# Accumulation flags of the matmuls that move edge records into bucket slots in PSUM

A Trainium2 kernel in Tile, reviewed for correctness before it was run.

## The reference

~~~python
import numpy as np
import jax
import jax.numpy as jnp
def _softmax(x, axis=-1):
    return jax.nn.softmax(x, axis=axis)
def _gelu(x):
    return jax.nn.gelu(x, approximate=True)
def _silu(x):
    return jax.nn.silu(x)
def _sigmoid(x):
    return jax.nn.sigmoid(x)
def _layernorm(x, axis=-1, eps=1e-05):
    m = jnp.mean(x, axis=axis, keepdims=True)
    v = jnp.var(x, axis=axis, keepdims=True)
    return (x - m) / jnp.sqrt(v + eps)
def _scatter_add(tgt, idx, src, axis=0):
    return tgt.at[idx].add(src)
def _segment_sum(src, seg, n):
    return jax.ops.segment_sum(src, seg, n)
kernel_name = 'mk_gnn_preln_d1_gnn_r8_5a7bb6'
def setup_inputs(seed: int=0):
    np.random.seed(seed)
    _w = jnp.asarray
    def _rec_inputs():
        import jax
        import jax.numpy as jnp
        _gk = jax.random.key(seed)
        x = 0.0001712 + 1 * jax.random.normal(jax.random.fold_in(_gk, 1), (12500, 16), jnp.float32)
        src = jax.random.randint(jax.random.fold_in(_gk, 2), (400000,), 0, 12500, jnp.int32)
        dst = jax.random.randint(jax.random.fold_in(_gk, 3), (400000,), 0, 12500, jnp.int32)
        _o = jnp.argsort(dst, stable=True)
        src = src[_o]
        dst = dst[_o]
        edge_attr_8 = 0.000714719 + 1.00021 * jax.random.normal(jax.random.fold_in(_gk, 11), (400000, 8), jnp.float32)
        return (x, src, dst, edge_attr_8)
    x, src, dst, edge_attr_8 = _rec_inputs()
    def _L0_gnn_setup():
        import jax, jax.numpy as jnp
        import numpy as np
        N_NODES = 6250
        N_EDGES = 50000
        D = 16
        E_FEAT = 8
        N_LAYERS = 3
        BN_EPS = 1e-05
        def _nnconv(x, src, dst, edge_attr, ew, eb, rw, rb):
            W = (edge_attr @ ew + eb).reshape(edge_attr.shape[0], x.shape[1], rw.shape[1])
            xj = x[src]
            msg = jnp.einsum('ei,eio->eo', xj, W)
            agg = jax.ops.segment_sum(msg, dst, num_segments=x.shape[0])
            return agg + x @ rw + rb
        def _batchnorm(x, gamma, beta):
            mean = jnp.mean(x, axis=0)
            var = jnp.mean(jnp.square(x - mean), axis=0)
            return (x - mean) * jax.lax.rsqrt(var + BN_EPS) * gamma + beta
        key = jax.random.key(seed)
        ks = jax.random.split(key, 12)
        x = jax.random.normal(ks[0], (N_NODES, D), dtype=jnp.float32)
        edge_index = jax.random.randint(ks[1], (2, N_EDGES), 0, N_NODES, dtype=jnp.int64)
        edge_attr = jax.random.normal(ks[2], (N_EDGES, E_FEAT), dtype=jnp.float32)
        s = 0.1
        edge_w = jax.random.normal(ks[3], (N_LAYERS, E_FEAT, D * D), dtype=jnp.float32) * s
        edge_b = jax.random.normal(ks[4], (N_LAYERS, D * D), dtype=jnp.float32) * s
        root_w = jax.random.normal(ks[5], (N_LAYERS, D, D), dtype=jnp.float32) * s
        root_b = jax.random.normal(ks[6], (N_LAYERS, D), dtype=jnp.float32) * s
        bn_gamma = jnp.ones((N_LAYERS - 1, D), dtype=jnp.float32)
        bn_beta = jnp.zeros((N_LAYERS - 1, D), dtype=jnp.float32)
        pred_w = jax.random.normal(ks[7], (D, D), dtype=jnp.float32) * s
        pred_b = jax.random.normal(ks[8], (D,), dtype=jnp.float32) * s
        return {'x': x, 'edge_index': edge_index, 'edge_attr': edge_attr, 'edge_w': edge_w, 'edge_b': edge_b, 'root_w': root_w, 'root_b': root_b, 'bn_gamma': bn_gamma, 'bn_beta': bn_beta, 'pred_w': pred_w, 'pred_b': pred_b}
    _L0_gnn_all = _L0_gnn_setup()
    _L0_gnn_in = {k: v for k, v in _L0_gnn_all.items() if k in ('edge_w', 'edge_b', 'root_w', 'root_b', 'bn_gamma', 'bn_beta', 'pred_w', 'pred_b')}
    del _L0_gnn_all
    return {'x': x, 'src': src, 'dst': dst, 'edge_attr_8': edge_attr_8, 'L0_gnn_edge_w': _L0_gnn_in['edge_w'], 'L0_gnn_edge_b': _L0_gnn_in['edge_b'], 'L0_gnn_root_w': _L0_gnn_in['root_w'], 'L0_gnn_root_b': _L0_gnn_in['root_b'], 'L0_gnn_bn_gamma': _L0_gnn_in['bn_gamma'], 'L0_gnn_bn_beta': _L0_gnn_in['bn_beta'], 'L0_gnn_pred_w': _L0_gnn_in['pred_w'], 'L0_gnn_pred_b': _L0_gnn_in['pred_b']}
def reference(x, src, dst, edge_attr_8, L0_gnn_edge_w, L0_gnn_edge_b, L0_gnn_root_w, L0_gnn_root_b, L0_gnn_bn_gamma, L0_gnn_bn_beta, L0_gnn_pred_w, L0_gnn_pred_b):
    import jax
    import jax.numpy as jnp
    def _L0_gnn_ref(x, edge_index, edge_attr, edge_w, edge_b, root_w, root_b, bn_gamma, bn_beta, pred_w, pred_b):
        import jax, jax.numpy as jnp
        import numpy as np
        N_NODES = 6250
        N_EDGES = 50000
        D = 16
        E_FEAT = 8
        N_LAYERS = 3
        BN_EPS = 1e-05
        def _nnconv(x, src, dst, edge_attr, ew, eb, rw, rb):
            W = (edge_attr @ ew + eb).reshape(edge_attr.shape[0], x.shape[1], rw.shape[1])
            xj = x[src]
            msg = jnp.einsum('ei,eio->eo', xj, W)
            agg = jax.ops.segment_sum(msg, dst, num_segments=x.shape[0])
            return agg + x @ rw + rb
        def _batchnorm(x, gamma, beta):
            mean = jnp.mean(x, axis=0)
            var = jnp.mean(jnp.square(x - mean), axis=0)
            return (x - mean) * jax.lax.rsqrt(var + BN_EPS) * gamma + beta
        src, dst = (edge_index[0], edge_index[1])
        h = x
        for i in range(N_LAYERS - 1):
            h = _nnconv(h, src, dst, edge_attr, edge_w[i], edge_b[i], root_w[i], root_b[i])
            h = _batchnorm(h, bn_gamma[i], bn_beta[i])
            h = jax.nn.relu(h)
        h = _nnconv(h, src, dst, edge_attr, edge_w[-1], edge_b[-1], root_w[-1], root_b[-1])
        h = jax.nn.relu(h)
        return h @ pred_w + pred_b
    edge_index = jnp.stack([src, dst])
    h = jnp.maximum(_layernorm(x, axis=-1), 0.0)
    x = x + _L0_gnn_ref(h, edge_index, edge_attr_8, L0_gnn_edge_w, L0_gnn_edge_b, L0_gnn_root_w, L0_gnn_root_b, L0_gnn_bn_gamma, L0_gnn_bn_beta, L0_gnn_pred_w, L0_gnn_pred_b)
    return x
_drawn_inputs = setup_inputs
def setup_inputs(seed=0):
    import zlib
    import numpy as np
    out = dict(_drawn_inputs(seed))
    spreads = {'L0_gnn_bn_gamma': (1.0, 0.2), 'L0_gnn_bn_beta': (0.0, 0.1)}
    factors = {'L0_gnn_root_b': 7.314}
    for name, (base, spread) in spreads.items():
        noise = np.random.default_rng([zlib.crc32(name.encode()), seed]).standard_normal(out[name].shape)
        drawn = base * np.exp(spread * noise) if base else spread * noise
        out[name] = jnp.asarray(drawn.astype(out[name].dtype))
    for name, factor in factors.items():
        out[name] = (out[name] * factor).astype(out[name].dtype)
    return out
~~~

## The kernel before

This version gave wrong values:

~~~text
output 0 (12500, 16): relative error 1.384e-01 (under 2e-2 is asked for); farthest at (1626, 3): -0.7079188823699951 for 2.3191027641296387
~~~

~~~python
from contextlib import ExitStack
import concourse.bass as bass
import concourse.tile as tile
from concourse import mybir
from concourse.bass import ds
from concourse.masks import make_identity
from concourse._compat import with_exitstack
FP = mybir.dt.float32
BF = mybir.dt.bfloat16
F16 = mybir.dt.float16
F8 = mybir.dt.float8e4
I32 = mybir.dt.int32
AF = mybir.ActivationFunctionType
ALU = mybir.AluOpType
AX = mybir.AxisListType
DVE = mybir.EngineType.DVE
PSUM = bass.MemoryType.PSUM
DRAM = bass.MemoryType.DRAM
P = 128
TU = 14
W = 64
BP = 125
CB = 4
QB = 3
NBKT = 33
NT = NBKT + 1
NH = 17
BH, BL = 4, 9
REC = 28
PG_STEP = 7
GROUPS = 85
CHUNK = 9
BAD = 1000.0
MAGIC = 12582912.0
IN_RANGE = "worked out from dst, whose entries are node numbers"
@with_exitstack
def kernel_body(
    ctx: ExitStack,
    tc: tile.TileContext,
    x: bass.AP,
    src: bass.AP,
    dst: bass.AP,
    edge_attr: bass.AP,
    edge_w: bass.AP,
    edge_b: bass.AP,
    root_w: bass.AP,
    root_b: bass.AP,
    bn_gamma: bass.AP,
    bn_beta: bass.AP,
    pred_w: bass.AP,
    pred_b: bass.AP,
    out: bass.AP,
):
    nc = tc.nc
    N, D = x.shape
    E, F = edge_attr.shape
    L = edge_w.shape[0]
    FD = F * D
    NC = N // BP
    NB = NC // CB
    EPS = 1e-5
    UE = P * TU
    NBU = 2 * GROUPS
    E0 = NBU * UE
    NPU = (E - E0) // UE
    TAIL = (E - E0 - NPU * UE) // P
    NU = NBU + NPU + (1 if TAIL else 0)
    assert N == BP * CB * NB and FD == P and NC == QB * NBKT + 1
    assert E == E0 + NPU * UE + TAIL * P and 4 * BH * W <= 1024
    const = ctx.enter_context(tc.tile_pool(name="const", bufs=1))
    dram = ctx.enter_context(tc.tile_pool(name="dram", bufs=1, space=DRAM))
    ident = const.tile([P, P], FP, name="ident")
    make_identity(nc, ident)
    def iota(name, shape, pattern, dtype, base=0, mult=0):
        t = const.tile(shape, dtype, name=name)
        nc.gpsimd.iota(t, pattern=pattern, base=base, channel_multiplier=mult,
                       allow_small_or_imprecise_dtypes=True)
        return t
    win = iota("win", [P, W], [[1, W]], FP)
    win1 = iota("win1", [P, W], [[1, W]], FP, base=1)
    bkts = iota("bkts", [P, NBKT], [[1, NBKT]], BF)
    codes = iota("codes", [P, BH * W], [[1, BH * W]], BF)
    digits = iota("digits", [P, BL, 2], [[1, BL], [0, 2]], BF)
    lanes = iota("lanes", [P, QB], [[P, QB]], FP, mult=1)
    firsts = iota("firsts", [P, BH * BL], [[P * QB, BH * BL]], FP)
    tri = const.tile([P, P], BF, name="tri")
    ones = const.tile([P, P], BF, name="ones")
    above = const.tile([P, P], BF, name="above")
    hT = const.tile([D, N + W], FP, name="hT")
    nodes = hT[:, :N].rearrange("d (p c) -> d p c", c=NC)
    nc.vector.memset(hT[:, N:], 0.0)
    h3 = const.tile([BP, NC, 3, D], BF, name="h3")
    srcs = const.tile([P, NPU * TU + TAIL], I32, name="srcs")
    rel = const.tile([P, NPU * TU + TAIL], FP, name="rel")
    base1 = const.tile([P, NU], FP, name="base1")
    wide = const.tile([P, NU], FP, name="wide")
    badu = const.tile([P, NBU], FP, name="badu")
    miscs = const.tile([P, GROUPS], I32, name="miscs")
    ctrl = const.tile([P, 2 * NU + 2], I32, name="ctrl")
    base_of, more_of, turns_of = 0, NU, 2 * NU
    ew = const.tile([FD, L, D], FP, name="ew")
    eb = const.tile([D, L, D], FP, name="eb")
    rw = const.tile([D, L, D], FP, name="rw")
    rb = const.tile([D, L], FP, name="rb")
    gamma = const.tile([D, L - 1], FP, name="gamma")
    beta = const.tile([D, L - 1], FP, name="beta")
    pw = const.tile([D, D], FP, name="pw")
    pb = const.tile([P, D], FP, name="pb")
    tables = [dram.tile([N, D], FP, name=f"table{i}") for i in range(L)]
    halves = [(0, NH, NH), (NH, NT, NT - NH - 1)]
    sel_d = [[dram.tile([BP, QB, n, P], F8, name=f"sel{g}_{k}")
              for k, (_, _, n) in enumerate(halves)] for g in range(GROUPS)]
    seg_d = [dram.tile([P, NT, W], FP, name=f"seg{g}") for g in range(GROUPS)]
    attr_d = [dram.tile([P, NT, F], FP, name=f"attr{g}") for g in range(GROUPS)]
    v_d = [dram.tile([NBKT, P], F16, name=f"v{g}") for g in range(GROUPS)]
    x_rows = x.rearrange("(p c) d -> p c d", c=NC)
    out_rows = out.rearrange("(p c) d -> p c d", c=NC)
    def units_of(a, name):
        whole = a[:(E - TAIL * P)] if len(a.shape) == 1 else a[:(E - TAIL * P), :]
        tail = a[(E - TAIL * P):] if len(a.shape) == 1 else a[(E - TAIL * P):, :]
        if len(a.shape) == 1:
            return (whole.rearrange("(u p t) -> p u t", p=P, t=TU),
                    tail.rearrange("(p t) -> p t", p=P) if TAIL else None)
        return (whole.rearrange("(u p t) f -> p u (t f)", p=P, t=TU),
                tail.rearrange("(p t) f -> p (t f)", p=P) if TAIL else None)
    src_u, src_tail = units_of(src, "src")
    dst_u, dst_tail = units_of(dst, "dst")
    ea_u, ea_tail = units_of(edge_attr, "ea")
    def root(ps, layer, b):
        block = nodes[:, :, b * CB:(b + 1) * CB]
        pr = ps.tile([D, BP * CB], FP, name="pr", tag="pr")
        nc.tensor.matmul(pr, rw[:, layer, :], block, start=True, stop=True)
        nc.scalar.activation(block, pr.rearrange("d (p c) -> d p c", c=CB), AF.Identity,
                             bias=rb[:, layer:layer + 1])
    def split(rows, pool, c0, c1):
        r = rows[:, c0:c1, :]
        rest = pool.tile([BP, c1 - c0, D], FP, name="rest")
        for k in range(2):
            nc.scalar.copy(h3[:, c0:c1, k, :], r)
            nc.vector.tensor_sub(rest, r, h3[:, c0:c1, k, :])
            r = rest
        nc.vector.tensor_copy(h3[:, c0:c1, 2, :], rest)
    with tc.tile_pool(name="first", bufs=1) as first, \
            tc.tile_pool(name="psf", bufs=2, space=PSUM) as psf:
        dsts = first.tile([P, NU, TU], I32, name="dsts")
        whole = NBU + NPU
        cut = whole // 2
        nc.sync.dma_start(dsts[:, :cut, :], dst_u[:, :cut, :])
        nc.scalar.dma_start(dsts[:, cut:whole, :], dst_u[:, cut:, :])
        if TAIL:
            nc.sync.dma_start(dsts[:, whole, :TAIL], dst_tail)
        xt = first.tile([BP, NC, D], FP, name="xt")
        nc.sync.dma_start(xt, x_rows)
        nc.sync.dma_start(srcs[:, :NPU * TU].rearrange("p (u t) -> p u t", t=TU),
                          src_u[:, NBU:, :])
        if TAIL:
            nc.sync.dma_start(srcs[:, NPU * TU:], src_tail)
        with nc.allow_non_contiguous_dma(reason="small weights"):
            nc.scalar.dma_start(rw, root_w.rearrange("l i o -> i l o"))
            nc.scalar.dma_start(rb, root_b.rearrange("l o -> o l"))
            nc.scalar.dma_start(ew, edge_w.rearrange("l f (i o) -> (f i) l o", o=D))
            nc.scalar.dma_start(eb, edge_b.rearrange("l (i o) -> i l o", o=D))
            nc.scalar.dma_start(gamma, bn_gamma.rearrange("l o -> o l"))
            nc.scalar.dma_start(beta, bn_beta.rearrange("l o -> o l"))
            nc.scalar.dma_start(pw, pred_w)
            nc.scalar.dma_start(pb, pred_b.rearrange("(a o) -> a o", a=1).broadcast_to([P, D]))
        nc.vector.memset(ones, 1.0)
        nc.gpsimd.affine_select(out=above, in_=ones, pattern=[[1, P]], base=0,
                                channel_multiplier=-1, compare_op=ALU.is_gt, fill=0.0)
        nc.vector.scalar_tensor_tensor(tri, ident, -4096.0, above, ALU.mult, ALU.add)
        to = first.tile([P, NU, TU], FP, name="to")
        nc.vector.tensor_copy(to[:, :whole, :], dsts[:, :whole, :])
        ends = first.tile([P, 2, NU], FP, name="ends")
        if TAIL:
            nc.vector.tensor_copy(to[:, whole, :TAIL], dsts[:, whole, :TAIL])
        for k, op in ((0, ALU.min), (1, ALU.max)):
            nc.vector.tensor_reduce(ends[:, k, :whole], to[:, :whole, :], AX.X, op)
            if TAIL:
                nc.vector.tensor_reduce(ends[:, k, whole:], to[:, whole:, :TAIL], AX.X, op)
        for u0 in range(0, NU, P):
            n = min(P, NU - u0)
            cols = first.tile([n, 2], FP, name="cols", tag="cols")
            for k, op in ((0, ALU.min), (1, ALU.max)):
                pe = psf.tile([n, P], FP, name="pe", tag="pt")
                nc.tensor.transpose(pe, ends[:, k, u0:u0 + n], ident)
                nc.vector.tensor_reduce(cols[:, k:k + 1], pe, AX.X, op)
            span = first.tile([n, 1], I32, name="span", tag="span")
            nc.vector.tensor_sub(span, cols[:, 1:2], cols[:, 0:1])
            nc.vector.tensor_single_scalar(span, span, W.bit_length() - 1,
                                           ALU.arith_shift_right)
            nc.vector.tensor_copy(cols[:, 1:2], span)
            for k, to_all in ((0, base1), (1, wide)):
                pc = psf.tile([P, n], FP, name="pc", tag="pt")
                nc.tensor.matmul(pc, cols[:, k:k + 1].to_broadcast([n, P]), ident[:n, :n],
                                 start=True, stop=True)
                nc.vector.tensor_copy(to_all[:, u0:u0 + n], pc)
        nc.vector.tensor_copy(ctrl[:, base_of:base_of + NU], base1)
        nc.vector.tensor_copy(ctrl[:, more_of + NBU:more_of + NU], wide[:, NBU:])
        nc.vector.tensor_sub(
            rel[:, :NPU * TU].rearrange("p (u t) -> p u t", t=TU), to[:, NBU:whole, :],
            base1[:, NBU:whole].unsqueeze(2).to_broadcast([P, NPU, TU]))
        if TAIL:
            nc.vector.tensor_sub(rel[:, NPU * TU:], to[:, whole, :TAIL],
                                 base1[:, whole:].to_broadcast([P, TAIL]))
        nc.vector.tensor_scalar_add(base1, base1, -1.0)
        stat = first.tile([BP, NC], FP, name="stat")
        rstd = first.tile([BP, NC], FP, name="rstd")
        sq = first.tile([BP, NC, D], FP, name="sq")
        def over_d(s):
            return s.unsqueeze(2).to_broadcast([BP, NC, D])
        nc.vector.tensor_reduce(stat, xt, AX.X, ALU.add)
        nc.vector.tensor_scalar_mul(stat, stat, 1.0 / D)
        nc.vector.tensor_sub(xt, xt, over_d(stat))
        nc.vector.tensor_mul(sq, xt, xt)
        nc.vector.tensor_reduce(stat, sq, AX.X, ALU.add)
        nc.vector.tensor_scalar(stat, stat, 1.0 / D, EPS, ALU.mult, ALU.add)
        nc.scalar.activation(rstd, stat, AF.Sqrt)
        nc.vector.reciprocal(rstd, rstd)
        nc.vector.tensor_mul(xt, xt, over_d(rstd))
        nc.vector.tensor_scalar_max(xt, xt, 0.0)
        nc.sync.dma_start(tables[0].rearrange("(p c) d -> p c d", c=NC), xt)
        split(xt, first, 0, NC)
        for b in range(NB):
            pt = psf.tile([D, CB, BP], FP, name="pt", tag="pt")
            for j in range(CB):
                nc.tensor.transpose(pt[:, j, :], xt[:, b * CB + j, :], ident[:BP, :BP])
            nc.vector.tensor_copy(
                nodes[:, :, b * CB:(b + 1) * CB].rearrange("d p c -> d c p"), pt)
            root(psf, 0, b)
    def floor_over(out_, in_, tmp, n):
        nc.vector.tensor_scalar(tmp, in_, 1.0 / n, (1.0 - n) / (2.0 * n), ALU.mult, ALU.add)
        nc.vector.tensor_scalar(out_, tmp, MAGIC, MAGIC, ALU.add, ALU.subtract)
    def numbers(pool, g0, g1):
        n = (g1 - g0) * 2
        shape = [P, n, TU]
        ints = pool.tile(shape, I32, name="ints", tag="ints", bufs=2)
        nc.sync.dma_start(ints, src_u[:, 2 * g0:2 * g1, :])
        dints = pool.tile(shape, I32, name="dints", tag="ints", bufs=2)
        nc.sync.dma_start(dints, dst_u[:, 2 * g0:2 * g1, :])
        s = pool.tile(shape, FP, name="s_f", tag="s_f")
        tmp = pool.tile(shape, FP, name="tmp", tag="tmp")
        ext = pool.tile(shape + [3], BF, name="ext", bufs=2)
        bkt = pool.tile(shape, BF, name="bkt", bufs=2)
        row = pool.tile(shape, FP, name="row", bufs=2)
        col = pool.tile(shape, BF, name="col", bufs=2)
        nc.vector.tensor_copy(s, ints)
        lo, blk, at = (ext[:, :, :, k] for k in range(3))
        floor_over(lo, s, tmp, NC)
        nc.vector.scalar_tensor_tensor(blk, lo, -float(NC), s, ALU.mult, ALU.add)
        floor_over(bkt, blk, tmp, QB)
        floor_over(s, bkt, tmp, BL)
        nc.vector.scalar_tensor_tensor(col, s, -float(BL), bkt, ALU.mult, ALU.add)
        nc.vector.tensor_scalar(row, s, float(W), 4096.0, ALU.mult, ALU.add)
        units = slice(2 * g0, 2 * g1)
        nc.vector.scalar_tensor_tensor(
            bkt, wide[:, units].unsqueeze(2).to_broadcast(shape), BAD, bkt, ALU.mult, ALU.add)
        nc.vector.tensor_copy(s, dints)
        nc.vector.tensor_sub(at, s, base1[:, units].unsqueeze(2).to_broadcast(shape))
        return ext, bkt, row, col
    def places(pool, ps, g, k, nums):
        _, bkt, row, col = nums
        us = slice(2 * k, 2 * k + 2)
        flat = [P, 2, TU]
        oh = pool.tile([P, 2, TU, NBKT], BF, name="ohb", bufs=2)
        nc.vector.tensor_tensor(
            oh, bkts.unsqueeze(1).unsqueeze(1).to_broadcast([P, 2, TU, NBKT]),
            bkt[:, us, :].unsqueeze(3).to_broadcast([P, 2, TU, NBKT]), ALU.is_equal)
        pr = ps.tile([P, 2, 512], FP, name="ranks")
        TB = TU * NBKT
        for s in range(2):
            nc.tensor.matmul(pr[:, s, :TB], tri, oh[:, s].rearrange("p t b -> p (t b)"),
                             start=True, stop=False, skip_group_check=True)
            for t in range(TU - 1):
                n = TU - 1 - t
                nc.tensor.matmul(
                    pr[:, s, (t + 1) * NBKT:TB].rearrange("p (t b) -> p t b", b=NBKT), ones,
                    oh[:, s, t, :].unsqueeze(1).to_broadcast([P, n, NBKT]),
                    start=False, stop=(t == TU - 2), skip_group_check=True)
        rank = pool.tile(flat, FP, name="rank", bufs=2)
        nc.vector.tensor_reduce(
            rank, pr[:, :, :TB].rearrange("p s (t b) -> p s t b", b=NBKT), AX.X, ALU.min)
        over = pool.tile([P, 2, TU + 1], BF, name="over", bufs=2)
        nc.vector.memset(over[:, :, TU:], 0.0)
        nc.vector.tensor_single_scalar(over[:, :, :TU], rank, W - 4096.0, ALU.is_ge)
        pm = ps.tile([P, 2, TU + 1], FP, name="pm", tag="pt")
        nc.tensor.matmul(pm, above, over, start=True, stop=False, skip_group_check=True)
        for t in range(TU):
            nc.tensor.matmul(pm[:, :, t + 1:], ones,
                             over[:, :, t:t + 1].to_broadcast([P, 2, TU - t]),
                             start=False, stop=(t == TU - 1), skip_group_check=True)
        bad = badu[:, 2 * g:2 * g + 2]
        nc.vector.tensor_scalar(bad, pm[:, :, TU], float(W), BAD, ALU.is_gt, ALU.mult)
        code = pool.tile(flat, FP, name="code", bufs=2)
        nc.vector.tensor_add(code, rank, row[:, us, :])
        far = pool.tile(flat, FP, name="far", bufs=2)
        first_of = float((NBKT // BL) * W)
        nc.vector.scalar_tensor_tensor(far, pm[:, :, :TU], first_of, code, ALU.add,
                                       ALU.subtract)
        nc.vector.tensor_mul(far, far, over[:, :, :TU])
        nc.vector.tensor_add(code, code, far)
        nc.vector.tensor_add(code, code, bad.unsqueeze(2).to_broadcast(flat))
        c2 = pool.tile(flat, BF, name="c2", bufs=2)
        nc.vector.tensor_scalar(c2, col[:, us, :], -1.0, float(NBKT % BL), ALU.mult, ALU.add)
        nc.vector.tensor_mul(c2, c2, over[:, :, :TU])
        nc.vector.tensor_add(c2, c2, col[:, us, :])
        dig = pool.tile([P, 2 * TU, BL, 2], BF, name="dig", bufs=2)
        nc.vector.tensor_tensor(
            dig.rearrange("p t a b -> p t (a b)"),
            digits.rearrange("p a b -> p (a b)").unsqueeze(1).to_broadcast([P, 2 * TU, 2 * BL]),
            c2.rearrange("p s t -> p (s t)").unsqueeze(2).to_broadcast([P, 2 * TU, 2 * BL]),
            ALU.is_equal)
        return code, dig
    def records(pool, g, k, nums):
        ea = pool.tile([P, 2, TU * F], FP, name="ea_s", bufs=2)
        nc.sync.dma_start(ea, ea_u[:, 2 * g:2 * g + 2, :])
        ea = ea.rearrange("p s (t f) -> p (s t) f", f=F)
        rec = pool.tile([P, 2 * TU, REC], BF, name="rec", bufs=2)
        nc.vector.memset(rec[:, :, 3 * F + 3:], 0.0)
        nc.scalar.copy(rec[:, :, 3 * F:3 * F + 3],
                       nums[0][:, 2 * k:2 * k + 2].rearrange("p s t e -> p (s t) e"))
        nc.scalar.copy(rec[:, :, :F], ea)
        nc.vector.tensor_sub(ea, ea, rec[:, :, :F])
        nc.scalar.copy(rec[:, :, F:2 * F], ea)
        nc.vector.tensor_sub(rec[:, :, 2 * F:3 * F], ea, rec[:, :, F:2 * F])
        return rec
    def move(pool, ps, code, dig, rec):
        moved = ps.tile([P, 2, 512], FP, name="moved")
        for t in range(TU):
            ops = []
            for s in range(2):
                j = s * TU + t
                oh = pool.tile([P, BH * W], BF, name="ohc", bufs=6)
                nc.vector.tensor_scalar(oh, codes, code[:, s, t:t + 1], None, ALU.is_equal)
                pd = pool.tile([P, BL, REC // 2, 2], BF, name="pd", bufs=6)
                nc.vector.tensor_tensor(
                    pd, dig[:, j].unsqueeze(2).to_broadcast([P, BL, REC // 2, 2]),
                    rec[:, j].rearrange("p (b c) -> p b c", c=2).unsqueeze(1).to_broadcast(
                        [P, BL, REC // 2, 2]), ALU.mult)
                ops.append((oh, pd))
            for bh in range(BH):
                for s in range(2):
                    oh, pd = ops[s]
                    o = (bh % 2) * BL * REC
                    nc.tensor.matmul(
                        moved[s * W:(s + 1) * W, bh // 2, o:o + BL * REC],
                        oh[:, bh * W:(bh + 1) * W], pd.rearrange("p a b c -> p (a b c)"),
                        start=(t == 0), stop=(t == TU - 1), skip_group_check=True)
        got = pool.tile([P, BH * BL, REC], FP, name="got", bufs=2)
        nc.scalar.copy(got.rearrange("p (h b) r -> p h (b r)", h=2),
                       moved[:, :, :2 * BL * REC])
        return got
    def keep(pool, ps, g, got):
        attr = pool.tile([P, NT, F], FP, name="attr_k", bufs=2)
        nc.vector.tensor_add(attr, got[:, :NT, :F], got[:, :NT, F:2 * F])
        nc.vector.tensor_add(attr, attr, got[:, :NT, 2 * F:3 * F])
        nc.sync.dma_start(attr_d[g], attr)
        lo, blk, at = (got[:, :NT, 3 * F + k] for k in range(3))
        v = pool.tile([P, NT], FP, name="v", bufs=2)
        nc.vector.scalar_tensor_tensor(v, blk, float(P), lo, ALU.mult, ALU.add)
        nc.vector.tensor_sub(v, v, firsts[:, :NT])
        nc.vector.scalar_tensor_tensor(miscs[:, g:g + 1], lo[:, NBKT:], float(NC),
                                       blk[:, NBKT:], ALU.mult, ALU.add)
        pv = ps.tile([NBKT, P], FP, name="pv", tag="pt")
        nc.tensor.transpose(pv, v[:, :NBKT], ident)
        vt = pool.tile([NBKT, P], F16, name="vt", bufs=2)
        nc.scalar.copy(vt, pv)
        nc.sync.dma_start(v_d[g], vt)
        for k, (t0, t1, _) in enumerate(halves):
            seg = pool.tile([P, NH, W], FP, name="seg_k", bufs=2)
            nc.vector.tensor_tensor(
                seg, win1.unsqueeze(1).to_broadcast([P, NH, W]),
                at[:, t0:t1].unsqueeze(2).to_broadcast([P, NH, W]), ALU.is_equal)
            nc.sync.dma_start(seg_d[g][:, t0:t1, :], seg)
    def selectors(pool, g):
        for k, (t0, _, n) in enumerate(halves):
            vb = pool.tile([BP, n, P], F16, name="vb", tag="vb", bufs=2)
            nc.sync.dma_start(
                vb.rearrange("p t s -> p (t s)"),
                v_d[g][t0:t0 + n, :].rearrange("t s -> (t s)").rearrange(
                    "(a n) -> a n", a=1).broadcast_to([BP, n * P]))
            for q in range(QB):
                sel = pool.tile([BP, n, P], BF, name="sel_k", tag="sel_k", bufs=2)
                nc.vector.tensor_scalar(sel, vb, lanes[:BP, q:q + 1], None, ALU.is_equal)
                sel8 = pool.tile([BP, n, P], F8, name="sel8", tag="sel8", bufs=2)
                nc.scalar.activation(sel8, sel, AF.Copy, saturate=False)
                nc.sync.dma_start(sel_d[g][k][:, q], sel8)
    def outer(z, attr):
        T = z.shape[1]
        nc.vector.tensor_mul(
            z[:, :, :F, :],
            attr.unsqueeze(3).to_broadcast([P, T, F, D]),
            z[:, :, F:F + 1, :].to_broadcast([P, T, F, D]),
        )
    class Sums:
        def __init__(self, layer, pool, ps, two):
            self.layer, self.pool, self.ps, self.two = layer, pool, ps, two
            self.segs = 0
        def new(self):
            return self.ps.tile([P, FD + D], FP, name="sums")
        def add(self, sums, ats, n):
            layer, pool = self.layer, self.pool
            s = pool.tile([P, FD + D], FP, name="s", bufs=2)
            nc.scalar.copy(s[:n], sums[:n])
            pt = self.ps.tile([P, 2, P], FP, name="pst", tag="pt")
            nc.tensor.transpose(pt[:, 0, :n], s[:n, :FD], ident[:n, :n])
            nc.tensor.transpose(pt[:D, 1, :n], s[:n, FD:], ident[:n, :n])
            st = pool.tile([P, 2, P], FP, name="st", bufs=2)
            nc.scalar.copy(st[:, 0, :n], pt[:, 0, :n])
            nc.scalar.copy(st[:D, 1, :n], pt[:D, 1, :n])
            po = self.ps.tile([D, P], FP, name="po", tag="pt")
            nc.tensor.matmul(po[:, :n], ew[:, layer, :], st[:, 0, :n], start=True, stop=False)
            nc.tensor.matmul(po[:, :n], eb[:, layer, :], st[:D, 1, :n], start=False, stop=True)
            for k, at in enumerate(ats):
                window = hT[:, ds(at, W)]
                nc.vector.tensor_add(window, window, po[:, k * W:(k + 1) * W])
        def gather(self, z, f0, idx):
            nc.gpsimd.indirect_dma_start(
                out=z, out_offset=None, in_=tables[self.layer],
                in_offset=bass.IndirectOffsetOnAxis(ap=idx, axis=0))
        def base(self, u):
            return nc.values_load(ctrl[0:1, base_of + u:base_of + u + 1], engines=[DVE],
                                  min_val=0, max_val=N - 1,
                                  skip_runtime_bounds_check_because=IN_RANGE)
        def sorted_group(self, g):
            pool = self.pool
            attr = pool.tile([P, NT, F], FP, name="attr", bufs=2)
            nc.sync.dma_start(attr, attr_d[g])
            sums = self.new()
            for k, (t0, t1, n) in enumerate(halves):
                sel = pool.tile([BP, QB, n, P], F8, name="sel", tag="sel", bufs=2)
                nc.sync.dma_start(sel, sel_d[g][k])
                seg = self.two[self.segs % len(self.two)]
                self.segs += 1
                for s in range(2):
                    rows = slice(s * W, (s + 1) * W)
                    nc.sync.dma_start(seg[rows, :t1 - t0, s], seg_d[g][rows, t0:t1, :])
                mid = t0 + (n + 1) // 2
                for a, b in ((t0, mid), (mid, t1)):
                    T = b - a
                    z = pool.tile([P, T, F + 1, D], FP, name="z", tag="z", bufs=3 if self.layer else 2)
                    nt = min(b, NBKT) - a
                    if nt < T:
                        self.gather(z[:, nt, F, :], F, miscs[:, g:g + 1])
                    px = self.ps.tile([P, nt, 3, D], FP, name="px", bufs=2)
                    for t in range(nt):
                        for q in range(QB):
                            nc.tensor.matmul(
                                px[:, t].rearrange("p s d -> p (s d)"),
                                sel[:, q, a + t - t0, :],
                                h3[:, (a + t) * QB + q].rearrange("p s d -> p (s d)"),
                                start=(q == 0), stop=(q == QB - 1))
                    nc.vector.tensor_reduce(z[:, :nt, F, :], px.rearrange("p t s d -> p t d s"),
                                            AX.X, ALU.add)
                    outer(z, attr[:, a:b, :])
                    for t in range(T):
                        nc.tensor.matmul(sums, seg[:, a + t - t0].rearrange("p s w -> p (s w)"),
                                         z[:, t].rearrange("p f d -> p (f d)"),
                                         start=(a + t == 0), stop=(a + t == NT - 1))
            self.add(sums, [self.base(2 * g), self.base(2 * g + 1)], P)
        def load_ea(self, u):
            ea = self.pool.tile([P, TU * F], FP, name="ea", bufs=4)
            if u < NPU:
                nc.sync.dma_start(ea, ea_u[:, NBU + u, :])
            else:
                nc.sync.dma_start(ea[:, :TAIL * F], ea_tail)
            return ea.rearrange("p (t f) -> p t f", f=F)
        def gathered(self, us):
            pool = self.pool
            sizes = [TU if u < NPU else TAIL for u in us]
            eas = [self.load_ea(u) for u in us]
            sums = self.new()
            for t0 in range(0, max(sizes), PG_STEP):
                part = []
                for k, u in enumerate(us):
                    t1 = min(t0 + PG_STEP, sizes[k])
                    if t1 <= t0:
                        part.append(None)
                        continue
                    T = t1 - t0
                    z = pool.tile([P, T, F + 1, D], FP, name="zg", tag="zg", bufs=4 if self.layer else 3)
                    for j in range(T):
                        c = u * TU + t0 + j
                        self.gather(z[:, j, F, :], F, srcs[:, c:c + 1])
                    outer(z, eas[k][:, t0:t1, :])
                    seg = pool.tile([P, T, W], FP, name="seg", tag="segg", bufs=4)
                    c = u * TU + t0
                    nc.vector.tensor_tensor(
                        seg, win.unsqueeze(1).to_broadcast([P, T, W]),
                        rel[:, c:c + T].unsqueeze(2).to_broadcast([P, T, W]), ALU.is_equal)
                    part.append((z, seg, T))
                for j in range(PG_STEP):
                    for k in range(len(us)):
                        if part[k] is None or j >= part[k][2]:
                            continue
                        z, seg, _ = part[k]
                        nc.tensor.matmul(sums[k * W:(k + 1) * W], seg[:, j, :],
                                         z[:, j].rearrange("p f d -> p (f d)"),
                                         start=(t0 + j == 0), stop=(t0 + j == sizes[k] - 1),
                                         skip_group_check=True)
            self.add(sums, [self.base(NBU + u) for u in us], len(us) * W)
        def further(self, u0, count, which, T, e0, w0):
            pool = self.pool
            width = P * T
            cut = slice(e0, e0 + count * width)
            s_v = src[cut].rearrange("(u p t) -> u p t", p=P, t=T)
            d_v = dst[cut].rearrange("(u p t) -> u p t", p=P, t=T)
            e_v = edge_attr[cut, :].rearrange("(u p t) f -> u p (t f)", p=P, t=T)
            turns = nc.values_load(ctrl[0:1, turns_of + which:turns_of + which + 1], min_val=0,
                                   max_val=count, skip_runtime_bounds_check_because=IN_RANGE)
            with tc.For_i(0, turns) as g:
                more = nc.values_load(ctrl[0:1, ds(g + (more_of + u0), 1)], min_val=0,
                                      max_val=(N - 1) // W + 1,
                                      skip_runtime_bounds_check_because=IN_RANGE)
                base = nc.values_load(ctrl[0:1, ds(g + (base_of + u0), 1)], engines=[DVE],
                                      min_val=0, max_val=N - 1,
                                      skip_runtime_bounds_check_because=IN_RANGE)
                idx = pool.tile([P, T], I32, name="idx", tag="idx", bufs=1)
                nc.sync.dma_start(idx, s_v[ds(g, 1)].rearrange("u p t -> (u p) t"))
                far_i = pool.tile([P, T], I32, name="far_i", tag="far_i", bufs=1)
                nc.sync.dma_start(far_i, d_v[ds(g, 1)].rearrange("u p t -> (u p) t"))
                ea = pool.tile([P, T * F], FP, name="ea_f", tag="ea_f", bufs=1)
                nc.sync.dma_start(ea, e_v[ds(g, 1)].rearrange("u p t -> (u p) t"))
                ea = ea.rearrange("p (t f) -> p t f", f=F)
                far = pool.tile([P, T], FP, name="far", tag="far", bufs=1)
                nc.vector.tensor_copy(far, far_i)
                first_of = pool.tile([P, 1], FP, name="first_of", tag="first_of", bufs=1)
                nc.vector.tensor_scalar_add(first_of, base1[:, ds(g + u0, 1)],
                                            float(w0 * W) + 1.0)
                nc.vector.tensor_sub(far, far, first_of.to_broadcast([P, T]))
                z = pool.tile([P, T, F + 1, D], FP, name="z_f", tag="z_f", bufs=1)
                for j in range(T):
                    self.gather(z[:, j, F, :], F, idx[:, j:j + 1])
                outer(z, ea)
                with tc.For_i(0, more) as w:
                    seg = pool.tile([P, T, W], FP, name="seg_f", tag="seg_f", bufs=1)
                    nc.vector.tensor_tensor(
                        seg, win.unsqueeze(1).to_broadcast([P, T, W]),
                        far.unsqueeze(2).to_broadcast([P, T, W]), ALU.is_equal)
                    sums = self.new()
                    for j in range(T):
                        nc.tensor.matmul(sums[:W], seg[:, j, :],
                                         z[:, j].rearrange("p f d -> p (f d)"),
                                         start=(j == 0), stop=(j == T - 1))
                    at = base + w * W + w0 * W
                    self.add(sums, [at.with_bounds(min_val=0, max_val=N - 1)], W)
                    nc.vector.tensor_scalar_add(far, far, -float(W))
        def rest(self):
            self.further(0, NBU, 0, TU, 0, 0)
            self.further(NBU, NPU, 1, TU, E0, 1)
            if TAIL:
                self.further(NBU + NPU, 1, 1, TAIL, E - TAIL * P, 1)
    def turns(pool):
        t = pool.tile([P, 2], FP, name="turns", bufs=1)
        more = pool.tile([P, NBU], FP, name="more", bufs=1)
        nc.vector.tensor_scalar_mul(badu, badu, 1.0 / BAD)
        nc.vector.tensor_scalar_add(more, wide[:, :NBU], 1.0)
        nc.vector.tensor_mul(more, more, badu)
        nc.vector.tensor_copy(ctrl[:, more_of:more_of + NBU], more)
        nc.vector.tensor_reduce(t[:, 0:1], badu, AX.X, ALU.max)
        nc.vector.tensor_reduce(t[:, 1:2], wide[:, NBU:], AX.X, ALU.max)
        nc.vector.tensor_single_scalar(t, t, 0.0, ALU.is_gt)
        nc.vector.tensor_scalar_mul(t[:, 0:1], t[:, 0:1], float(NBU))
        nc.vector.tensor_scalar_mul(t[:, 1:2], t[:, 1:2], float(NPU))
        nc.vector.tensor_copy(ctrl[:, turns_of:], t)
    pairs = [list(range(NU - NBU))[i:i + 2] for i in range(0, NU - NBU, 2)]
    two = [const.tile([P, NH, 2, W], FP, name=f"seg2_{i}") for i in range(2)]
    for t in two:
        for s in range(2):
            nc.gpsimd.memset(t[(1 - s) * W:(2 - s) * W, :, s], 0.0)
    def layer_sum(layer):
        with tc.tile_pool(name=f"l{layer}", bufs=2) as pool, \
                tc.tile_pool(name=f"ps{layer}", bufs=1, space=PSUM) as ps:
            sums = Sums(layer, pool, ps, two)
            done = 0
            nums, got = None, None
            def some(g):
                nonlocal done
                until = (g + 1) * len(pairs) // GROUPS
                while done < until:
                    sums.gathered(pairs[done])
                    done += 1
            if layer:
                for g in range(GROUPS):
                    sums.sorted_group(g)
                    some(g)
            else:
                with tc.tile_pool(name="sort", bufs=1) as sort:
                    for g in range(GROUPS + 2):
                        if g < GROUPS:
                            k = g % CHUNK
                            if k == 0:
                                nums = numbers(sort, g, min(g + CHUNK, GROUPS))
                            code, dig = places(sort, ps, g, k, nums)
                            rec = records(sort, g, k, nums)
                            got = move(sort, ps, code, dig, rec)
                            keep(sort, ps, g, got)
                        if 0 <= g - 1 < GROUPS:
                            selectors(sort, g - 1)
                        if g >= 2:
                            sums.sorted_group(g - 2)
                            some(g - 2)
                    turns(sort)
        with tc.tile_pool(name=f"f{layer}", bufs=1) as pool, \
                tc.tile_pool(name=f"psf{layer}", bufs=1, space=PSUM) as ps:
            Sums(layer, pool, ps, None).rest()
    def rows_of(ps, b, weights, name):
        pr = ps.tile([BP, CB, D], FP, name=name, tag="pt")
        for j in range(CB):
            nc.tensor.matmul(pr[:, j, :], nodes[:, :, b * CB + j], weights, start=True, stop=True)
        return pr
    def normalise(layer):
        with tc.tile_pool(name=f"n{layer}", bufs=1) as npool, \
                tc.tile_pool(name=f"psn{layer}", bufs=2, space=PSUM) as ps:
            width = N // 25
            stats = npool.tile([D, 25, nc.vector.BN_STATS_DIM], FP, name="stats")
            for k in range(25):
                nc.vector.bn_stats(stats[:, k, :], hT[:, k * width:(k + 1) * width])
            mv = npool.tile([D, nc.vector.BN_AGGR_DIM], FP, name="mv")
            nc.vector.bn_aggr(mv, stats)
            scale = npool.tile([D, 1], FP, name="scale")
            nc.vector.tensor_scalar_add(scale, mv[:, 1:2], EPS)
            nc.scalar.activation(scale, scale, AF.Sqrt)
            nc.vector.reciprocal(scale, scale)
            nc.vector.tensor_mul(scale, scale, gamma[:, layer:layer + 1])
            rows = npool.tile([BP, NC, D], FP, name="rows")
            for b in range(NB):
                block = nodes[:, :, b * CB:(b + 1) * CB]
                nc.vector.tensor_scalar(block, block, mv[:, 0:1], scale, ALU.subtract, ALU.mult)
                nc.scalar.activation(block, block, AF.Relu, bias=beta[:, layer:layer + 1])
                pr = rows_of(ps, b, ident[:D, :D], "ph")
                nc.vector.tensor_copy(rows[:, b * CB:(b + 1) * CB, :], pr)
                root(ps, layer + 1, b)
            split(rows, npool, 0, NC)
            nc.sync.dma_start(tables[layer + 1].rearrange("(p c) d -> p c d", c=NC), rows)
    def predict():
        with tc.tile_pool(name="last", bufs=1) as last, \
                tc.tile_pool(name="psl", bufs=2, space=PSUM) as ps:
            rows = last.tile([BP, NC, D], FP, name="rows")
            nc.sync.dma_start(rows, x_rows)
            nc.vector.tensor_add(rows, rows, pb[:BP, :].unsqueeze(1).to_broadcast([BP, NC, D]))
            for b in range(NB):
                block = nodes[:, :, b * CB:(b + 1) * CB]
                nc.scalar.activation(block, block, AF.Relu)
                pr = rows_of(ps, b, pw, "py")
                cut = rows[:, b * CB:(b + 1) * CB, :]
                nc.vector.tensor_add(cut, cut, pr)
            nc.sync.dma_start(out_rows, rows)
    for layer in range(L):
        layer_sum(layer)
        if layer + 1 < L:
            normalise(layer)
    predict()
_INS = ['x', 'src', 'dst', 'edge_attr_8', 'L0_gnn_edge_w', 'L0_gnn_edge_b', 'L0_gnn_root_w',
        'L0_gnn_root_b', 'L0_gnn_bn_gamma', 'L0_gnn_bn_beta', 'L0_gnn_pred_w', 'L0_gnn_pred_b']
def kernel(**inputs):
    import numpy as np
    import concourse.bacc as bacc
    from concourse.bass_utils import run_bass_kernel_spmd
    nc = bacc.Bacc("TRN2", target_bir_lowering=False, num_devices=1)
    arrays, args = {}, []
    for name in _INS:
        a = np.ascontiguousarray(inputs[name])
        arrays[f"in_{name}"] = a
        args.append(nc.dram_tensor(f"in_{name}", a.shape, mybir.dt.from_np(a.dtype),
                                   kind="ExternalInput").ap())
    shape = arrays["in_x"].shape
    args.append(nc.dram_tensor("out_x", shape, FP, kind="ExternalOutput").ap())
    with tile.TileContext(nc) as tc:
        kernel_body(tc, *args)
    r = run_bass_kernel_spmd(nc, [arrays], core_ids=[0])
    return r.results[0]["out_x"]
~~~

## The change

The `move` step sends each edge record of two units to its bucket slot by a one-hot matmul, summing the `TU` columns in PSUM. Two high digits share each bank of `moved`, side by side in its columns. The change opens each bank once, with the first even digit's matmul, and lets the odd digit's first matmul land on columns whose written-bits are already clear. Every later matmul then accumulates onto both halves.

~~~diff
--- before.py
+++ after.py
@@ -343,9 +343,10 @@
                     o = (bh % 2) * BL * REC
                     nc.tensor.matmul(
                         moved[s * W:(s + 1) * W, bh // 2, o:o + BL * REC],
                         oh[:, bh * W:(bh + 1) * W], pd.rearrange("p a b c -> p (a b c)"),
-                        start=(t == 0), stop=(t == TU - 1), skip_group_check=True)
+                        start=(t == 0 and bh % 2 == 0), stop=(t == TU - 1),
+                        skip_group_check=True)
         got = pool.tile([P, BH * BL, REC], FP, name="got", bufs=2)
         nc.scalar.copy(got.rearrange("p (h b) r -> p h (b r)", h=2),
                        moved[:, :, :2 * BL * REC])
         return got
~~~

## The check

The check is the build for the chip, then a run in the instruction-level simulator with its race detector on. The run must end, and the outputs must be finite and agree with the reference within bounds. The ways it can end:

A. it passes
B. a data race: two accesses to the same memory (SBUF, PSUM or DRAM) that nothing orders, a PSUM bank conflict among them
C. a semaphore race: a wait that different increments can meet, or an increment or clear that is not ordered with a wait and can change what the wait sees
D. deadlock or hang: instructions wait on each other for ever, whether the build finds the cycle, the simulator stops, or the run times out
E. NaN or inf turns up in an output or on the way
F. wrong values: finite, but they differ from the reference by more than the check allows
G. a read of memory that was never written or still holds another tile's data, or an access out of bounds
H. the build refuses the kernel: no space, an operand or instruction that the hardware rules do not allow, or a check of the builder such as low-precision accumulation
I. the chip stops the program with an error

## The review, before the run

**The changed accumulation.** `moved` is `[P, 2, 512]` fp32, two banks. Digit `bh` goes to bank `bh // 2` at column `(bh % 2) * 252`, so digits 0 and 1 share bank 0 and digits 2 and 3 share bank 1. The PSUM page of the Trainium skill says that a starting matmul clears the written-bits of the whole 2 KiB bank in the quadrants it writes, and that a matmul without the flag overwrites where the bit is clear.

- Old code, `t == 0`: digit 0 starts and writes columns 0..251. Digit 1 then starts and clears those bits. At `t == 1` digit 0 overwrites, so the first column's records of digits 0 and 2 are lost. That is about 1/14 × 54% ≈ 3.9% of the sorted edges. Sorted edges are 304640 of 400000, so roughly 2.9% of all edges vanish in each of three layers. An error near 0.14 fits this.
- New code, `t == 0`: `bh = 0` starts for `s = 0` (quadrants 0, 1) and `s = 1` (quadrants 2, 3). `bh = 1` has no start, finds bits clear on columns 252..503 in all four quadrants, and overwrites. `bh = 2` does the same for bank 1, then `bh = 3`. From `t = 1` every bit is set and everything adds.
- 504 ≤ 512 columns, so neither half leaves its bank. Stale data from the previous group is never added, because each even digit reopens its bank.

**Order.** The fix needs digit 0 before digit 1 in each bank and half. The loop has `bh` outside `s`. All these matmuls are on one engine, write the same banks of one tile, and are kept in program order. `moved` has one buffer, and the next group's first write waits for `nc.scalar.copy(got...)`.

**The same hazard elsewhere.**
- `ranks`: the `tri` matmul starts over all 462 columns, one bank per `s`; later ones only add. Safe.
- `pm`: `above` starts over the full `[P, 2, 15]`. Safe.
- `sums` in `gathered`: units use partitions 0..63 and 64..127, different quadrants. Safe.
- `px`: the groups for `t` are closed one after another; a later start clears bits only of finished sums. Safe.
- `po`: one start, one add. Safe.

**Slots and ranks.** A unit has 1792 edges, about 54 per bucket against `W = 64`. Overflow plus column 99 is about 26 against 64 places. `code` is 64·bh + rank, at most 255, exact in bf16. Spill goes to 192 + prefix with digit 6, which is bucket 33. No two records share a slot, so each sum has one nonzero term.

**Empty slots.** `at` is 0 and `win1` begins at 1, so `seg` is zero. A selector hit on node 0 in bucket 0 is harmless. `miscs` becomes 0 there, a legal row.

**Numerics.** `ext` holds numbers up to 124, 99 and 64, exact in bf16. `v` reaches −12288 in steps of 384, exact in fp16. Attributes and `h3` use three bf16 parts. Node spans are about 56 ± 1.5, so `wide` stays zero, and with spills of about 26 against 64 as well the `further` loops take no trips.

**PSUM room.** ranks 2, moved 2, sums 1, pt 1, px 2: eight banks, as before. No shape, tile or semaphore differs from the version that ran to its end.

**Least trust.** The place is `start=(t == 0 and bh % 2 == 0)` for odd digits. It writes columns of this tile for the first time without a start flag, over bytes last used by an earlier `moved`. If the simulator counted that as a read, it would be refused. With written-bits followed per element it is an overwrite. A second remaining value fault is the other risk; the trace of ranks, buckets, windows, batch norm and prediction found none.

Chances: A 86%, B 1%, C 0.5%, D 1%, E 1%, F 7%, G 2.5%, H 0.5%, I 0.5%.

Forecast: A

## The result

The version passed the check.

## Why

**The earlier run decides the cause.** The version before failed with `relative error 1.384e-01`. The diff changes one argument, from `start=(t == 0)` to `start=(t == 0 and bh % 2 == 0)`, and this version passes. The lost values came from that flag.

**What the old flag did.** `o = (bh % 2) * BL * REC` places digits 0 and 1 at columns 0..251 and 252..503 of bank 0. Digits 2 and 3 share bank 1 in the same way. The Trainium skill's page "PSUM — Partial Sum Buffer" says that a starting matmul clears the written-bits of its whole 2 KiB bank in each quadrant it writes, and keeps the data that it does not itself write.

At `t == 0` digit 1's start therefore cleared the bits digit 0 had just set. At `t == 1` digit 0 overwrote instead of adding. The records of column 0 with digits 0 or 2 were gone, and their slots were empty. Each of those digits covers 27 of 100 node columns, so about 54% of one column in fourteen was lost. That is about 3.9% of the 304640 sorted edges.

**Why the new flag holds.**
- *Clear before first write.* For a given `t`, `for bh in range(BH)` is outside `for s in range(2)`, so the even digit comes first in its bank for both `s`. The odd digit's first matmul finds clear bits and overwrites. From `t = 1` every bit is set and all matmuls add.
- *Both halves opened.* Output rows are `s * W:(s + 1) * W`, that is 0..63 or 64..127. Each covers two whole quadrants, and both values of `s` issue the start.
- *Inside one bank.* Two times 252 is 504 columns, under 512.
- *Next group.* `moved` has one buffer. Tile orders the read by `nc.scalar.copy(got...)` before the next group's first write, and that group opens both banks again.

**Slips that would break it (none was run).**
- Starting on the odd digit only would make its clear come after the even digit's write, and on a chip the old loss would return.
- `start=(t == 0 and bh == 0)` would leave bank 1 unopened, so on a chip a later group would add onto an earlier group's records.
- Adding `s == 0` to the condition would leave partitions 64..127 unopened in the same way.

**The neighbouring accumulations.**
- `ranks` starts once per bank, over all 462 columns.
- `pm` starts once over its full width.
- `gathered` starts twice in one bank, but on partitions 0..63 and 64..127, which are different quadrants.
- `px` starts once per `t` in a shared bank, after the previous `t` has finished its three matmuls, so only finished sums lose their bits.

**What stays open.** The remaining error of the passing run is not shown. The link from 3.9% of sorted edges to an error of 0.138 is only a plausible estimate. By the counts, spans are near 56 against 64 and spills near 26 against 64, so the `further` loops should take no trips. If so, their bodies have not been exercised. Inputs with uneven degrees were not run.

## On a chip

The Trainium skill's page "PSUM — Partial Sum Buffer" gives the start-once-per-bank-and-quadrant idiom for disjoint columns, based on trn2 measurements, and every bank and quadrant of `moved` is opened by a starting matmul, so bits left by an earlier kernel should not matter. No chip run is shown, so timing and the chip's own values for this kernel remain open.

## The review in hindsight

The forecast was right. The deciding step was to follow the written-bits trip by trip: "`bh = 1` has no start, finds bits clear on columns 252..503 in all four quadrants, and overwrites." It checked both values of `s`, both banks and the reopening by the next group. It then looked for the same pattern in `ranks`, `pm`, `sums` and `px`, and separated finished sums from open ones.

Its stated doubt, a first write without a start over bytes last used by an earlier `moved`, is closed by the run: the simulator accepted it and the values agreed.

One step was looser than the rest. "An error near 0.14 fits this" gives no calculation from 2.9% of the edges to the relative error, so it could not by itself rule out a second value fault. The review covered that with its trace of the other stages and kept 7% for F, and the pass has since settled it for this input, within the check's bounds.

## What to carry to other kernels

When several accumulation groups share a PSUM bank, list every starting matmul by bank and quadrant, and ask whose open sum it clears. Disjoint columns do not protect a group whose accumulation is still open. For groups that are open at once on disjoint columns, give the start to the first matmul issued in each bank and quadrant and to none of the others, and confirm from the loop order that it really comes first there. Groups on different partitions of one quadrant that share columns are not covered by this, because the bits there are kept per quadrant and column. A start in a shared bank clears no open sum when the neighbouring sums are already finished or lie in quadrants that it does not write.
